# Prologue and tail rescheduling of a three-layer GRU graph kernel: split layer norm across Vector and Scalar engines, reordered state and weight preparation

A Trainium2 kernel in raw Bass, reviewed for correctness before it was run.

## The reference

~~~python
import numpy as np
import jax
import jax.numpy as jnp
def _softmax(x, axis=-1):
    return jax.nn.softmax(x, axis=axis)
def _gelu(x):
    return jax.nn.gelu(x, approximate=True)
def _silu(x):
    return jax.nn.silu(x)
def _sigmoid(x):
    return jax.nn.sigmoid(x)
def _layernorm(x, axis=-1, eps=1e-05):
    m = jnp.mean(x, axis=axis, keepdims=True)
    v = jnp.var(x, axis=axis, keepdims=True)
    return (x - m) / jnp.sqrt(v + eps)
def _scatter_add(tgt, idx, src, axis=0):
    return tgt.at[idx].add(src)
def _segment_sum(src, seg, n):
    return jax.ops.segment_sum(src, seg, n)
kernel_name = 'mk_adj_preln_d1_adj_r2_cc79fe'
def setup_inputs(seed: int=0):
    np.random.seed(seed)
    _w = jnp.asarray
    def _rec_inputs():
        import jax
        import jax.numpy as jnp
        _gk = jax.random.key(seed)
        x = -0.0002928 + 1 * jax.random.normal(jax.random.fold_in(_gk, 1), (64, 128, 128), jnp.float32)
        _a = jax.random.bernoulli(jax.random.fold_in(_gk, 2), 0.0625, (64, 128, 128))
        adj = _a.astype(jnp.int32)
        return (x, adj)
    x, adj = _rec_inputs()
    def _L0_gnn_setup():
        import jax, jax.numpy as jnp
        import numpy as np
        OUT = 128
        NUM_LAYERS = 3
        def _gru_cell(inp, h, w_ih, w_hh, b_ih, b_hh):
            gi = inp @ w_ih.T + b_ih
            gh = h @ w_hh.T + b_hh
            i_r, i_z, i_n = jnp.split(gi, 3, axis=-1)
            h_r, h_z, h_n = jnp.split(gh, 3, axis=-1)
            r = jax.nn.sigmoid(i_r + h_r)
            z = jax.nn.sigmoid(i_z + h_z)
            n = jnp.tanh(i_n + r * h_n)
            return (1.0 - z) * n + z * h
        key = jax.random.key(seed)
        ks = jax.random.split(key, 8)
        B, N, D = (32, 256, 128)
        x = jax.random.normal(ks[0], (B, N, D), dtype=jnp.float32)
        adj = jax.random.randint(ks[1], (B, N, N), 0, 2, dtype=jnp.int32)
        s = 1.0 / np.sqrt(OUT)
        weight = jax.random.uniform(ks[2], (NUM_LAYERS, OUT, OUT), jnp.float32, -s, s)
        w_ih = jax.random.uniform(ks[3], (3 * OUT, OUT), jnp.float32, -s, s)
        w_hh = jax.random.uniform(ks[4], (3 * OUT, OUT), jnp.float32, -s, s)
        b_ih = jax.random.uniform(ks[5], (3 * OUT,), jnp.float32, -s, s)
        b_hh = jax.random.uniform(ks[6], (3 * OUT,), jnp.float32, -s, s)
        return {'x': x, 'adj': adj, 'weight': weight, 'w_ih': w_ih, 'w_hh': w_hh, 'b_ih': b_ih, 'b_hh': b_hh}
    _L0_gnn_all = _L0_gnn_setup()
    _L0_gnn_in = {k: v for k, v in _L0_gnn_all.items() if k in ('weight', 'w_ih', 'w_hh', 'b_ih', 'b_hh')}
    del _L0_gnn_all
    return {'x': x, 'adj': adj, 'L0_gnn_weight': _L0_gnn_in['weight'], 'L0_gnn_w_ih': _L0_gnn_in['w_ih'], 'L0_gnn_w_hh': _L0_gnn_in['w_hh'], 'L0_gnn_b_ih': _L0_gnn_in['b_ih'], 'L0_gnn_b_hh': _L0_gnn_in['b_hh']}
def reference(x, adj, L0_gnn_weight, L0_gnn_w_ih, L0_gnn_w_hh, L0_gnn_b_ih, L0_gnn_b_hh):
    import jax
    import jax.numpy as jnp
    def _L0_gnn_ref(x, adj, weight, w_ih, w_hh, b_ih, b_hh):
        import jax, jax.numpy as jnp
        import numpy as np
        OUT = 128
        NUM_LAYERS = 3
        def _gru_cell(inp, h, w_ih, w_hh, b_ih, b_hh):
            gi = inp @ w_ih.T + b_ih
            gh = h @ w_hh.T + b_hh
            i_r, i_z, i_n = jnp.split(gi, 3, axis=-1)
            h_r, h_z, h_n = jnp.split(gh, 3, axis=-1)
            r = jax.nn.sigmoid(i_r + h_r)
            z = jax.nn.sigmoid(i_z + h_z)
            n = jnp.tanh(i_n + r * h_n)
            return (1.0 - z) * n + z * h
        A = (adj != 0).astype(x.dtype)
        h = x
        L = weight.shape[0]
        for i in range(L):
            m = jnp.einsum('bnd,de->bne', h, weight[i])
            aggr = jnp.einsum('bst,bsd->btd', A, m)
            h = _gru_cell(aggr, h, w_ih, w_hh, b_ih, b_hh)
        return h
    h = jnp.maximum(_layernorm(x, axis=-1), 0.0)
    x = x + _L0_gnn_ref(h, adj, L0_gnn_weight, L0_gnn_w_ih, L0_gnn_w_hh, L0_gnn_b_ih, L0_gnn_b_hh)
    return x
_drawn_inputs = setup_inputs
def setup_inputs(seed=0):
    import zlib
    import numpy as np
    out = dict(_drawn_inputs(seed))
    spreads = {}
    factors = {}
    for name, (base, spread) in spreads.items():
        noise = np.random.default_rng([zlib.crc32(name.encode()), seed]).standard_normal(out[name].shape)
        drawn = base * np.exp(spread * noise) if base else spread * noise
        out[name] = jnp.asarray(drawn.astype(out[name].dtype))
    for name, factor in factors.items():
        out[name] = (out[name] * factor).astype(out[name].dtype)
    return out
~~~

## The kernel before

This version passed the check below.

~~~python
from contextlib import ExitStack
import concourse.bass as bass
from concourse import mybir
def gnn_residual_kernel(nc, x, adj, weight, w_ih, w_hh, b_ih, b_hh, out):
    f32, f32r, i32 = mybir.dt.float32, mybir.dt.float32r, mybir.dt.int32
    ALU = mybir.AluOpType
    ACT = mybir.ActivationFunctionType
    B, N, D = x.shape
    L = weight.shape[0]
    P = 128
    assert N == P and D == P and L == 3
    PER = 4
    COLS = PER * N
    GROUPS = B // PER
    EPS = 1e-5
    order = [(0, 0), (0, 1), (0, 2), (1, 0), (1, 1), (0, 3), (2, 0), (1, 2), (2, 1)]
    for i in range(4, GROUPS - 2):
        order += [(l, i - l) for l in range(L)]
    F = GROUPS - 1
    order += [(0, F - 1), (1, F - 2), (0, F), (2, F - 3), (1, F - 1), (1, F), (2, F - 2), (2, F - 1), (2, F)]
    STEPS = len(order)
    at = {s: n for n, s in enumerate(order)}
    assert STEPS == L * GROUPS
    def transpose_slot(n):
        l, g = order[n]
        made = at[(l - 1, g)] if l else max(g - 3, -2)
        return max(n - 2, made + 2)
    def aggregate_slot(n):
        return max(transpose_slot(n) if order[n][0] else 0, n - 1)
    FIRST = 3 * L + 2
    RING = 3
    PERIOD = 2 * L
    ROUNDS = (STEPS - 10 - FIRST) // PERIOD
    AFTER = FIRST + ROUNDS * PERIOD
    LAST = STEPS + 2
    x_v = x.rearrange("b n d -> n b d")
    adj_v = adj.rearrange("b s t -> s b t")
    out_v = out.rearrange("b n d -> n b d")
    ctx = ExitStack()
    with ctx:
        def sb(name, shape, dt=f32):
            return ctx.enter_context(nc.sbuf_tensor(name, shape, dt))
        def sem(name):
            return ctx.enter_context(nc.semaphore(name))
        def layer_sems(name):
            return [sem(f"{name}_{l}") for l in range(L)]
        x_all = sb("x_all", [P, B * D])
        mask_all = sb("mask_all", [P, B * N])
        adj_raw = [sb(f"adj_raw{p}", [P, PER, N], i32) for p in range(2)]
        out_rows = [sb(f"out_rows{p}", [P, PER, D]) for p in range(2)]
        ident = sb("ident", [P, P])
        w_nat = sb("w_nat", [P, L, P])
        wih_nat = sb("wih_nat", [P, 3, P])
        whh_nat = sb("whh_nat", [P, 3, P])
        wT = sb("wT", [P, L, P])
        wihT = sb("wihT", [P, 3 * P])
        v_hi = [sb(f"v_hi{l}", [P, 3 * P], f32r) for l in range(L)]
        v_lo = [sb(f"v_lo{l}", [P, 3 * P], f32r) for l in range(L)]
        whh_hi = sb("whh_hi", [P, 3 * P], f32r)
        whh_lo = sb("whh_lo", [P, 3 * P], f32r)
        bi = sb("bi", [P, 3])
        bh = sb("bh", [P, 3])
        b_rz = sb("b_rz", [P, 2])
        half_power = sb("half_power", [P, PER])
        warm = sb("warm", [P, PER])
        stats = [sb(f"stats{p}", [P, PER, 6]) for p in range(2)]
        mean_var = [sb(f"mean_var{p}", [P, PER, 2]) for p in range(2)]
        var_eps = [sb(f"var_eps{p}", [P, PER]) for p in range(2)]
        rstd = [sb(f"rstd{p}", [P, PER]) for p in range(2)]
        relu_nat = [sb(f"relu_nat{p}", [P, COLS]) for p in range(2)]
        nat = [sb(f"nat{k}", [P, COLS]) for k in range(RING)]
        g_hi = [sb(f"g_hi{k}", [P, COLS], f32r) for k in range(RING)]
        g_lo = [sb(f"g_lo{k}", [P, COLS], f32r) for k in range(RING)]
        r_sb = [sb(f"r{k}", [P, COLS]) for k in range(RING)]
        z_sb = [sb(f"z{k}", [P, COLS]) for k in range(RING)]
        rh = [sb(f"rh{k}", [P, COLS]) for k in range(RING)]
        n_sb = [sb(f"n{k}", [P, COLS]) for k in range(RING)]
        zd = [sb(f"zd{k}", [P, COLS]) for k in range(RING)]
        h = [[sb(f"h{l}_{p}", [P, COLS]) for p in range(2)] for l in range(L + 1)]
        h_hi = [[sb(f"h_hi{l}_{p}", [P, COLS], f32r) for p in range(2)] for l in range(L)]
        h_lo = [[sb(f"h_lo{l}_{p}", [P, COLS], f32r) for p in range(2)] for l in range(L)]
        h_spare = sb("h_spare", [P, COLS])
        def bank(name):
            return ctx.enter_context(nc.psum_tensor(name, [P, COLS], f32))
        ps_t = [bank("ps_t0"), bank("ps_t1")]
        ps_out, ps_g, ps_hn, ps_r, ps_in, ps_z = (bank(f"ps_{b}") for b in ("out", "g", "hn", "r", "in", "z"))
        ps_whhT, ps_wihT, ps_wT, ps_v = ps_hn, ps_r, ps_in, [ps_z, ps_out, ps_out]
        x_loaded = [sem(f"x_loaded{p}") for p in range(2)]
        adj_loaded = [sem(f"adj_loaded{p}") for p in range(2)]
        stored = [sem(f"stored{p}") for p in range(2)]
        w_loaded, wih_loaded, whh_loaded, b_loaded = sem("w_loaded"), sem("wih_loaded"), sem("whh_loaded"), sem("b_loaded")
        ident_zero, ident_ready, power_ready = sem("ident_zero"), sem("ident_ready"), sem("power_ready")
        wT_made, wihT_made, whhT_made, v_made = sem("wT_made"), sem("wihT_made"), sem("whhT_made"), sem("v_made")
        wT_ready, wihT_ready, bias_ready = sem("wT_ready"), sem("wihT_ready"), sem("bias_ready")
        weights_hi, weights_lo = sem("weights_hi"), sem("weights_lo")
        bn_done, stats_done, var_done, rstd_done = sem("bn_done"), sem("stats_done"), sem("var_done"), sem("rstd_done")
        normed_done, relu_done, mask_done, h0_done = sem("normed_done"), sem("relu_done"), sem("mask_done"), sem("h0_done")
        transposed = layer_sems("transposed")
        nat_done = layer_sems("nat_done")
        h_hi_done, h_lo_done = layer_sems("h_hi_done"), layer_sems("h_lo_done")
        aggregated = layer_sems("aggregated")
        g_hi_done, g_lo_done = layer_sems("g_hi_done"), layer_sems("g_lo_done")
        hn_made, r_made, in_made, z_made = (layer_sems(s) for s in ("hn_made", "r_made", "in_made", "z_made"))
        r_done, z_done, rh_done, pre_done = (layer_sems(s) for s in ("r_done", "z_done", "rh_done", "pre_done"))
        n_done, diff_done, zd_done, h_done = (layer_sems(s) for s in ("n_done", "diff_done", "zd_done", "h_done"))
        out_transposed, out_ready = sem("out_transposed"), sem("out_ready")
        class Step:
            def __init__(self, n, it):
                self.n, self.l, self.g0 = n, *order[n]
                self.it = it
                self.g = self.g0 + 2 * it
                self.parity = self.g0 % 2
                self.pair = self.g0 // 2 + it
                self.in_loop = not isinstance(it, int)
                self.ring = n % RING
            def user(self):
                return [Step(self.n - RING, self.it)] if self.n >= RING else []
            def before(self):
                return Step(self.n - 1, self.it) if self.n else None
        def prepared(s, it, stage, when):
            def time(n):
                if n == s:
                    return "own"
                return "early" if stage == "transpose" and aggregate_slot(n) == s else "late"
            slot_of = transpose_slot if stage == "transpose" else aggregate_slot
            return [Step(n, it) for n in range(max(s - 3, 0), min(s + 6, STEPS)) if slot_of(n) == s and time(n) == when]
        def transposed_before(st):
            return Step(st.n - 2, st.it) if st.n >= 2 else None
        def first_steps(s, it, lead, done):
            n = s + lead
            return [Step(n, it)] if n < STEPS and order[n][0] == 0 and order[n][1] >= done else []
        def run_slots(eng, slot):
            for s in range(FIRST):
                slot(s, 0)
            with eng.Fori(0, ROUNDS) as it:
                for s in range(FIRST, FIRST + PERIOD):
                    slot(s, it)
            for s in range(AFTER, LAST):
                slot(s, 0)
        SPARE = [(1, 2), (2, GROUPS - 1)]
        def state(l, st):
            return h_spare if (l, st.g0) in SPARE and not st.in_loop else h[l][st.parity]
        def gates(s, it):
            return [Step(s, it)] if 0 <= s < STEPS else []
        def soon(st):
            return not st.in_loop and any(n.l == st.l + 1 and n.g0 == st.g0 for n in prepared(st.n + 2, 0, "transpose", "early"))
        FINAL = Step(STEPS - 1, 0)
        HALVES = [slice(k * COLS // 2, (k + 1) * COLS // 2) for k in range(2)]
        Z_BANKS, OUT_BANKS = [ps_z, ps_g], [ps_hn, ps_in]
        V_TAKEN = {1: 1, 3: 2}
        EARLY = [Step(at[(0, g)], 0) for g in range(3)]
        block = ctx.enter_context(nc.Block())
        @block.sync
        def _(sp):
            def load(g, p):
                sp.dma_start(x_all[:, bass.ts(g, COLS)].rearrange("n (b d) -> n b d", d=D),
                             x_v[:, bass.ts(g, PER), :]).then_inc(x_loaded[p], 16)
                sp.dma_start(adj_raw[p][:, :, :], adj_v[:, bass.ts(g, PER), :]).then_inc(adj_loaded[p], 16)
            def load_after(g, p):
                sp.wait_ge(stats_done, g + 1)
                sp.wait_ge(mask_done, g + 1)
                load(g + 2, p)
            def store(g, p):
                sp.wait_ge(out_ready, g + 1)
                sp.dma_start(out_v[:, bass.ts(g, PER), :], out_rows[p][:, :, :]).then_inc(stored[p], 16)
            STORES_BEHIND = 4
            for p in range(2):
                load(p, p)
            for g in range(STORES_BEHIND):
                load_after(g, g % 2)
            with sp.Fori(0, (GROUPS - 2 - STORES_BEHIND) // 2) as it:
                for p in range(2):
                    load_after(2 * it + (STORES_BEHIND + p), p)
                    store(2 * it + p, p)
            for g in range(GROUPS - 2 - STORES_BEHIND, GROUPS - 1):
                store(g, g % 2)
            for k in range(2):
                graphs = slice(k * PER // 2, (k + 1) * PER // 2)
                sp.wait_ge(out_ready, GROUPS + k)
                sp.dma_start(out_v[:, (GROUPS - 1) * PER + graphs.start:(GROUPS - 1) * PER + graphs.stop, :],
                             out_rows[1][:, graphs, :]).then_inc(stored[1], 16)
            sp.wait_ge(stored[0], 16 * (GROUPS // 2))
            sp.wait_ge(stored[1], 16 * (GROUPS // 2 + 1))
        @block.gpsimd
        def _(pool):
            pool.memset(ident[:, :], 0.0).then_inc(ident_zero, 1)
            pool.memset(half_power[:, :], -0.5).then_inc(power_ready, 1)
            pool.wait_ge(ident_zero, 1)
            pool.affine_select(out=ident[:, :], in_=ident[:, :], compare_op=ALU.not_equal, fill=1.0, base=0,
                               pattern=[[-1, P]], channel_multiplier=1).then_inc(ident_ready, 1)
            pool.wait_ge(power_ready, 1)
            def inverse_deviation(st):
                pool.wait_ge(var_done, st.g + 1)
                pool.tensor_tensor(rstd[st.parity][:, :], var_eps[st.parity][:, :], half_power[:, :], ALU.pow) \
                    .then_inc(rstd_done, 1)
            def first_state(st):
                pool.wait_ge(h_lo_done[0], st.g + 1)
                if st.g0 >= 2 or st.in_loop:
                    pool.wait_ge(diff_done[0], st.g - 1)
                pool.tensor_tensor(h[0][st.parity][:, :], h_hi[0][st.parity][:, :].bitcast(f32),
                                   h_lo[0][st.parity][:, :].bitcast(f32), ALU.add).then_inc(h0_done, 1)
            def difference(st):
                pool.wait_ge(n_done[st.l], st.g + 1)
                if st.l == 0:
                    pool.wait_ge(h0_done, st.g + 1)
                for last in st.user():
                    pool.wait_ge(h_done[last.l], last.g + 1)
                pool.tensor_tensor(zd[st.ring][:, :], state(st.l, st)[:, :], n_sb[st.ring][:, :], ALU.subtract) \
                    .then_inc(diff_done[st.l], 1)
            def update(st):
                pool.wait_ge(z_done[st.l], st.g + 1)
                pool.wait_ge(diff_done[st.l], st.g + 1)
                pool.tensor_tensor(zd[st.ring][:, :], z_sb[st.ring][:, :], zd[st.ring][:, :], ALU.mult) \
                    .then_inc(zd_done[st.l], 1)
            def state_lo(st):
                pool.wait_ge(h_hi_done[st.l + 1], st.g + 1)
                pool.tensor_tensor(h_lo[st.l + 1][st.parity][:, :], state(st.l + 1, st)[:, :],
                                   h_hi[st.l + 1][st.parity][:, :].bitcast(f32), ALU.subtract) \
                    .then_inc(h_lo_done[st.l + 1], 1)
            def slot(s, it):
                if s == 0:
                    for st in EARLY:
                        inverse_deviation(st)
                for st in gates(s - 1, it):
                    if st.n != FINAL.n:
                        difference(st)
                        update(st)
                for st in gates(s - 2, it):
                    if st.l < L - 1:
                        state_lo(st)
                for when in ("own", "early", "late"):
                    for st in prepared(s, it, "transpose", when):
                        if st.l == 0:
                            first_state(st)
                for st in first_steps(s, it, 4, 3):
                    inverse_deviation(st)
            run_slots(pool, slot)
        @block.scalar
        def _(act):
            act.dma_start(w_nat[:, :, :], weight.rearrange("l d e -> d l e")).then_inc(w_loaded, 16)
            act.dma_start(wih_nat[:, :, :], w_ih.rearrange("(c p) e -> p c e", p=P)).then_inc(wih_loaded, 16)
            act.dma_start(whh_nat[:, :, :], w_hh.rearrange("(c p) e -> p c e", p=P)).then_inc(whh_loaded, 16)
            with nc.allow_non_contiguous_dma(reason="two columns of biases"):
                act.dma_start(bi[:, :], b_ih.rearrange("(c p) -> p c", p=P)).then_inc(b_loaded, 16)
                act.dma_start(bh[:, :], b_hh.rearrange("(c p) -> p c", p=P)).then_inc(b_loaded, 16)
            act.wait_ge(power_ready, 1)
            act.activation(warm[:, :], half_power[:, :], ACT.Sigmoid)
            act.wait_ge(wT_made, 1)
            act.copy(wT[:, :, :].rearrange("p l d -> p (l d)"), ps_wT[:, 0:L * P]).then_inc(wT_ready, 1)
            act.wait_ge(wihT_made, 1)
            act.copy(wihT[:, :], ps_wihT[:, 0:3 * P]).then_inc(wihT_ready, 1)
            act.wait_ge(whhT_made, 1)
            act.copy(whh_hi[:, :], ps_whhT[:, 0:3 * P]).then_inc(weights_hi, 1)
            def v_part_hi(l):
                act.wait_ge(v_made, l + 1)
                act.copy(v_hi[l][:, :], ps_v[l][:, 0:3 * P]).then_inc(weights_hi, 1)
            def take_transposed(st):
                act.wait_ge(transposed[st.l], st.g + 1)
                if st.l == 0:
                    if st.g0 >= 2 or st.in_loop:
                        act.wait_ge(z_made[0], st.g - 1)
                        act.wait_ge(h0_done, st.g - 1)
                    act.copy(h_hi[0][st.parity][:, :], ps_t[st.n % 2][:, :]).then_inc(h_hi_done[0], 1)
                else:
                    for last in st.user():
                        act.wait_ge(aggregated[last.l], last.g + 1)
                    act.copy(nat[st.ring][:, :], ps_t[st.n % 2][:, :]).then_inc(nat_done[st.l], 1)
            def aggregate_hi(st):
                act.wait_ge(aggregated[st.l], st.g + 1)
                for last in st.user():
                    act.wait_ge(z_made[last.l], last.g + 1)
                act.copy(g_hi[st.ring][:, :], ps_g[:, :]).then_inc(g_hi_done[st.l], 1)
            def reset_gate(st):
                act.wait_ge(r_made[st.l], st.g + 1)
                for last in st.user():
                    act.wait_ge(rh_done[last.l], last.g + 1)
                act.activation(r_sb[st.ring][:, :], ps_r[:, :], ACT.Sigmoid, bias=b_rz[:, 0:1]).then_inc(r_done[st.l], 1)
            def update_gate(st):
                act.wait_ge(z_made[st.l], st.g + 1)
                for last in st.user():
                    act.wait_ge(zd_done[last.l], last.g + 1)
                act.activation(z_sb[st.ring][:, :], ps_z[:, :], ACT.Sigmoid, bias=b_rz[:, 1:2]).then_inc(z_done[st.l], 1)
            def final_update_gate(st):
                for k, cols in enumerate(HALVES):
                    act.wait_ge(z_made[st.l], st.g + 1 + k)
                    act.activation(z_sb[st.ring][:, cols], Z_BANKS[k][:, cols], ACT.Sigmoid, bias=b_rz[:, 1:2]) \
                        .then_inc(z_done[st.l], 1)
            def candidate(st):
                act.wait_ge(pre_done[st.l], st.g + 1)
                for last in st.user():
                    act.wait_ge(h_done[last.l], last.g + 1)
                act.activation(n_sb[st.ring][:, :], rh[st.ring][:, :], ACT.Tanh, bias=bi[:, 2:3]).then_inc(n_done[st.l], 1)
            def state_hi(st):
                act.wait_ge(h_done[st.l], st.g + 1)
                if st.g0 >= 2 or st.in_loop:
                    act.wait_ge(z_made[st.l + 1], st.g - 1)
                act.copy(h_hi[st.l + 1][st.parity][:, :], state(st.l + 1, st)[:, :]).then_inc(h_hi_done[st.l + 1], 1)
            def slot(s, it):
                for when in ("own", "early"):
                    for st in prepared(s, it, "transpose", when):
                        if s or when == "own":
                            take_transposed(st)
                for st in gates(s - 1, it):
                    if st.n == FINAL.n:
                        final_update_gate(st)
                    else:
                        update_gate(st)
                for st in prepared(s, it, "aggregate", "own"):
                    aggregate_hi(st)
                if s == 0:
                    v_part_hi(0)
                    act.wait_ge(bias_ready, 1)
                for st in gates(s, it):
                    reset_gate(st)
                if s == 0:
                    for st in prepared(s, it, "transpose", "early"):
                        take_transposed(st)
                for st in prepared(s, it, "aggregate", "late"):
                    aggregate_hi(st)
                for st in prepared(s, it, "transpose", "late"):
                    take_transposed(st)
                for st in gates(s, it):
                    candidate(st)
                for st in gates(s - 1, it):
                    if st.l < L - 1:
                        state_hi(st)
                if s in V_TAKEN:
                    v_part_hi(V_TAKEN[s])
            run_slots(act, slot)
        @block.vector
        def _(dve):
            def row_statistics(st):
                dve.wait_ge(x_loaded[st.parity], 16 * (st.pair + 1))
                for b in range(PER):
                    ins = dve.bn_stats(stats[st.parity][:, b, :], x_all[:, bass.ds(st.g * COLS + b * D, D)])
                ins.then_inc(bn_done, 1)
            def mask(st):
                dve.wait_ge(adj_loaded[st.parity], 16 * (st.pair + 1))
                if st.in_loop:
                    dve.wait_ge(bn_done, st.g + 1)
                dve.tensor_scalar(mask_all[:, bass.ts(st.g, COLS)],
                                  adj_raw[st.parity][:, :, :].rearrange("s b t -> s (b t)"),
                                  0, None, ALU.not_equal).then_inc(mask_done, 1)
            def aggregate_statistics(st):
                if not st.in_loop:
                    dve.wait_ge(bn_done, st.g + 1)
                for b in range(PER):
                    ins = dve.bn_aggr(mean_var[st.parity][:, b, :], stats[st.parity][:, b, :])
                ins.then_inc(stats_done, 1)
                dve.wait_ge(stats_done, st.g + 1)
                dve.tensor_scalar(var_eps[st.parity][:, :], mean_var[st.parity][:, :, 1], EPS, None, ALU.add) \
                    .then_inc(var_done, 1)
            def normalise(st):
                rows = relu_nat[st.parity]
                dve.wait_ge(rstd_done, st.g + 1)
                if st.g0 >= 2 or st.in_loop:
                    dve.wait_ge(aggregated[0], st.g - 1)
                    dve.wait_ge(transposed[0], st.g - 1)
                for b in range(PER):
                    ins = dve.tensor_scalar(rows[:, b * D:(b + 1) * D], x_all[:, bass.ds(st.g * COLS + b * D, D)],
                                            mean_var[st.parity][:, b, 0:1], rstd[st.parity][:, b:b + 1],
                                            ALU.subtract, ALU.mult)
                ins.then_inc(normed_done, 1)
                dve.wait_ge(normed_done, st.g + 1)
                dve.tensor_scalar(rows[:, :], rows[:, :], 0.0, None, ALU.max).then_inc(relu_done, 1)
            def first_state_lo(st):
                dve.wait_ge(h_hi_done[0], st.g + 1)
                if st.g0 >= 2 or st.in_loop:
                    dve.wait_ge(h0_done, st.g - 1)
                dve.tensor_tensor(h_lo[0][st.parity][:, :], ps_t[st.n % 2][:, :], h_hi[0][st.parity][:, :].bitcast(f32),
                                  ALU.subtract).then_inc(h_lo_done[0], 1)
            def aggregate_lo(st):
                dve.wait_ge(g_hi_done[st.l], st.g + 1)
                dve.tensor_tensor(g_lo[st.ring][:, :], ps_g[:, :], g_hi[st.ring][:, :].bitcast(f32), ALU.subtract) \
                    .then_inc(g_lo_done[st.l], 1)
            def reset_product(st):
                dve.wait_ge(hn_made[st.l], st.g + 1)
                dve.wait_ge(r_done[st.l], st.g + 1)
                for last in st.user():
                    dve.wait_ge(n_done[last.l], last.g + 1)
                dve.scalar_tensor_tensor(out=rh[st.ring][:, :], in0=ps_hn[:, :], scalar=bh[:, 2:3], in1=r_sb[st.ring][:, :],
                                         op0=ALU.add, op1=ALU.mult).then_inc(rh_done[st.l], 1)
            def candidate_input(st):
                dve.wait_ge(in_made[st.l], st.g + 1)
                dve.wait_ge(rh_done[st.l], st.g + 1)
                dve.tensor_tensor(rh[st.ring][:, :], ps_in[:, :], rh[st.ring][:, :], ALU.add).then_inc(pre_done[st.l], 1)
            def new_state(st):
                dve.wait_ge(zd_done[st.l], st.g + 1)
                if st.l < L - 1 and st.g0 >= 2 and not st.in_loop and (st.l + 1, st.g0) not in SPARE:
                    dve.wait_ge(diff_done[st.l + 1], st.g - 1)
                dve.tensor_tensor(state(st.l + 1, st)[:, :], n_sb[st.ring][:, :], zd[st.ring][:, :], ALU.add) \
                    .then_inc(h_done[st.l], 1)
            def final_new_state(st):
                dve.wait_ge(n_done[st.l], st.g + 1)
                dve.tensor_tensor(zd[st.ring][:, :], state(st.l, st)[:, :], n_sb[st.ring][:, :], ALU.subtract) \
                    .then_inc(diff_done[st.l], 1)
                dve.wait_ge(diff_done[st.l], st.g + 1)
                for k, cols in enumerate(HALVES):
                    dve.wait_ge(z_done[st.l], st.g + 1 + k)
                    dve.tensor_tensor(zd[st.ring][:, cols], z_sb[st.ring][:, cols], zd[st.ring][:, cols], ALU.mult) \
                        .then_inc(zd_done[st.l], 1)
                    dve.wait_ge(zd_done[st.l], st.g + 1 + k)
                    dve.tensor_tensor(h[L][st.parity][:, cols], n_sb[st.ring][:, cols], zd[st.ring][:, cols], ALU.add) \
                        .then_inc(h_done[st.l], 1)
            def final_residual(st):
                dve.wait_ge(stored[st.parity], 16 * st.pair)
                rows = out_rows[st.parity][:, :, :].rearrange("n b d -> n (b d)")
                for k, cols in enumerate(HALVES):
                    dve.wait_ge(out_transposed, st.g + 1 + k)
                    dve.tensor_tensor(rows[:, cols], OUT_BANKS[k][:, cols],
                                      x_all[:, st.g * COLS + cols.start:st.g * COLS + cols.stop], ALU.add) \
                        .then_inc(out_ready, 1)
            def residual(st):
                dve.wait_ge(out_transposed, st.g + 1)
                if st.g0 >= 2 or st.in_loop:
                    dve.wait_ge(stored[st.parity], 16 * st.pair)
                dve.tensor_tensor(out_rows[st.parity][:, :, :].rearrange("n b d -> n (b d)"), ps_out[:, :],
                                  x_all[:, bass.ts(st.g, COLS)], ALU.add).then_inc(out_ready, 1)
            row_statistics(EARLY[0])
            aggregate_statistics(EARLY[0])
            mask(EARLY[0])
            normalise(EARLY[0])
            row_statistics(EARLY[1])
            aggregate_statistics(EARLY[1])
            def v_part_lo(l):
                dve.wait_ge(weights_hi, l + 2)
                dve.tensor_tensor(v_lo[l][:, :], ps_v[l][:, 0:3 * P], v_hi[l][:, :].bitcast(f32), ALU.subtract) \
                    .then_inc(weights_lo, 1)
            def slot(s, it):
                def first_states_lo(when):
                    for st in prepared(s, it, "transpose", when):
                        if st.l == 0:
                            first_state_lo(st)
                first_states_lo("own")
                if s == 0:
                    dve.wait_ge(weights_hi, 1)
                    dve.tensor_tensor(whh_lo[:, :], ps_whhT[:, 0:3 * P], whh_hi[:, :].bitcast(f32), ALU.subtract) \
                        .then_inc(weights_lo, 1)
                for st in prepared(s, it, "aggregate", "own"):
                    aggregate_lo(st)
                if s == 0:
                    v_part_lo(0)
                    normalise(EARLY[1])
                    dve.wait_ge(b_loaded, 32)
                    dve.tensor_tensor(b_rz[:, :], bi[:, 0:2], bh[:, 0:2], ALU.add).then_inc(bias_ready, 1)
                    mask(EARLY[1])
                    row_statistics(EARLY[2])
                    aggregate_statistics(EARLY[2])
                    mask(EARLY[2])
                    normalise(EARLY[2])
                for st in first_steps(s, it, 4, 3):
                    row_statistics(st)
                    mask(st)
                    aggregate_statistics(st)
                for st in first_steps(s, it, 3, 3):
                    normalise(st)
                if s == FINAL.n:
                    residual(Step(s - 2, it))
                for st in gates(s, it):
                    reset_product(st)
                for st in gates(s - 1, it):
                    if soon(st):
                        new_state(st)
                first_states_lo("early")
                for st in prepared(s, it, "aggregate", "late"):
                    aggregate_lo(st)
                for st in gates(s, it):
                    candidate_input(st)
                first_states_lo("late")
                for st in gates(s - 1, it):
                    if st.n == FINAL.n:
                        final_new_state(st)
                    elif not soon(st):
                        new_state(st)
                for st in gates(s - 2, it):
                    if st.n == FINAL.n:
                        final_residual(st)
                    elif st.l == L - 1 and s != FINAL.n:
                        residual(st)
                if s in V_TAKEN:
                    v_part_lo(V_TAKEN[s])
            run_slots(dve, slot)
        @block.tensor
        def _(pe):
            def transpose4(dst, src):
                for b in range(PER):
                    ins = pe.transpose(dst[:, b * P:(b + 1) * P], src[:, b * P:(b + 1) * P], ident[:, :])
                return ins
            def transpose_state(st):
                if st.l == 0:
                    src = relu_nat[st.parity]
                    pe.wait_ge(relu_done, st.g + 1)
                else:
                    src = state(st.l, st)
                    pe.wait_ge(h_done[st.l - 1], st.g + 1)
                last = transposed_before(st)
                if last and last.l == 0:
                    pe.wait_ge(h_lo_done[0], last.g + 1)
                elif last:
                    pe.wait_ge(nat_done[last.l], last.g + 1)
                transpose4(ps_t[st.n % 2], src).then_inc(transposed[st.l], 1)
            def transpose_out(st):
                pe.wait_ge(h_done[L - 1], st.g + 1)
                if st.g0 or st.in_loop:
                    pe.wait_ge(out_ready, st.g)
                transpose4(ps_out, h[L][st.parity]).then_inc(out_transposed, 1)
            def final_transpose_out(st):
                for k, cols in enumerate(HALVES):
                    pe.wait_ge(h_done[L - 1], st.g + 1 + k)
                    for b in range(cols.start, cols.stop, P):
                        ins = pe.transpose(OUT_BANKS[k][:, b:b + P], h[L][st.parity][:, b:b + P], ident[:, :])
                    ins.then_inc(out_transposed, 1)
            def aggregate(st):
                if st.l == 0:
                    rows = relu_nat[st.parity]
                    pe.wait_ge(relu_done, st.g + 1)
                    pe.wait_ge(mask_done, st.g + 1)
                else:
                    rows = nat[st.ring]
                    pe.wait_ge(nat_done[st.l], st.g + 1)
                last = st.before()
                if last:
                    pe.wait_ge(g_lo_done[last.l], last.g + 1)
                for b in range(PER):
                    cols = slice(b * P, (b + 1) * P)
                    ins = pe.matmul(ps_g[:, cols], rows[:, cols], mask_all[:, bass.ds(st.g * COLS + b * N, N)],
                                    start=True, stop=True)
                ins.then_inc(aggregated[st.l], 1)
            def product(ps, w_hi, w_lo, gate, a_hi, a_lo, start, stop, cols=slice(0, COLS)):
                rows = slice(gate * P, (gate + 1) * P)
                pe.matmul(ps[:, cols], w_hi[:, rows], a_hi[:, cols], start=start, stop=False)
                pe.matmul(ps[:, cols], w_hi[:, rows], a_lo[:, cols], start=False, stop=False)
                return pe.matmul(ps[:, cols], w_lo[:, rows], a_hi[:, cols], start=False, stop=stop)
            def state_part(st, ps, gate, stop, **part):
                return product(ps, whh_hi, whh_lo, gate, h_hi[st.l][st.parity], h_lo[st.l][st.parity], True, stop, **part)
            def aggregate_part(st, ps, gate, start, **part):
                return product(ps, v_hi[st.l], v_lo[st.l], gate, g_hi[st.ring], g_lo[st.ring], start, True, **part)
            def hidden_candidate(st):
                pe.wait_ge(h_hi_done[st.l], st.g + 1)
                pe.wait_ge(h_lo_done[st.l], st.g + 1)
                last = st.before()
                if last:
                    pe.wait_ge(rh_done[last.l], last.g + 1)
                state_part(st, ps_hn, 2, True).then_inc(hn_made[st.l], 1)
            def reset(st):
                pe.wait_ge(h_hi_done[st.l], st.g + 1)
                pe.wait_ge(h_lo_done[st.l], st.g + 1)
                last = st.before()
                if last:
                    pe.wait_ge(r_done[last.l], last.g + 1)
                state_part(st, ps_r, 0, False)
                pe.wait_ge(g_hi_done[st.l], st.g + 1)
                pe.wait_ge(g_lo_done[st.l], st.g + 1)
                if st.g0 == 0 and not st.in_loop:
                    pe.wait_ge(weights_lo, st.l + 2)
                aggregate_part(st, ps_r, 0, False).then_inc(r_made[st.l], 1)
            def input_candidate(st):
                last = st.before()
                if last:
                    pe.wait_ge(pre_done[last.l], last.g + 1)
                aggregate_part(st, ps_in, 2, True).then_inc(in_made[st.l], 1)
            def update(st):
                last = st.before()
                if last:
                    pe.wait_ge(z_done[last.l], last.g + 1)
                for ps, cols in zip(Z_BANKS, HALVES) if st.n == FINAL.n else [(ps_z, slice(0, COLS))]:
                    state_part(st, ps, 1, False, cols=cols)
                    aggregate_part(st, ps, 1, False, cols=cols).then_inc(z_made[st.l], 1)
            def keep_busy(n):
                for _ in range(n):
                    pe.matmul(ps_g[:, 0:P], ident[:, :], ident[:, :], start=True, stop=True)
            pe.wait_ge(ident_ready, 1)
            keep_busy(12)
            pe.wait_ge(w_loaded, 16)
            for l in range(L):
                ins = pe.transpose(ps_wT[:, l * P:(l + 1) * P], w_nat[:, l, :], ident[:, :])
            ins.then_inc(wT_made, 1)
            pe.wait_ge(wih_loaded, 16)
            for c in range(3):
                ins = pe.transpose(ps_wihT[:, c * P:(c + 1) * P], wih_nat[:, c, :], ident[:, :])
            ins.then_inc(wihT_made, 1)
            pe.wait_ge(whh_loaded, 16)
            for c in range(3):
                ins = pe.transpose(ps_whhT[:, c * P:(c + 1) * P], whh_nat[:, c, :], ident[:, :])
            ins.then_inc(whhT_made, 1)
            def make_v(l):
                if l == 0:
                    pe.wait_ge(wT_ready, 1)
                    pe.wait_ge(wihT_ready, 1)
                if l == 2:
                    pe.wait_ge(weights_lo, 3)
                pe.matmul(ps_v[l][:, 0:3 * P], wT[:, l, :], wihT[:, :], start=True, stop=True).then_inc(v_made, 1)
            def slot(s, it):
                def transposes(when):
                    for st in prepared(s, it, "transpose", when):
                        transpose_state(st)
                def aggregates(when):
                    for st in prepared(s, it, "aggregate", when):
                        aggregate(st)
                transposes("own")
                if s == 0:
                    aggregates("own")
                    make_v(0)
                    pe.wait_ge(weights_lo, 1)
                if s != FINAL.n:
                    for st in gates(s, it):
                        hidden_candidate(st)
                if s:
                    aggregates("own")
                    transposes("early")
                for st in gates(s, it):
                    reset(st)
                if s == FINAL.n:
                    transpose_out(Step(s - 2, it))
                    hidden_candidate(FINAL)
                if s == 0:
                    transposes("early")
                aggregates("late")
                transposes("late")
                for st in gates(s - 2, it):
                    if st.n == FINAL.n:
                        final_transpose_out(st)
                    elif st.l == L - 1 and s != FINAL.n:
                        transpose_out(st)
                for st in gates(s, it):
                    input_candidate(st)
                    update(st)
                if s == 0:
                    make_v(1)
                if s == 2:
                    make_v(2)
            run_slots(pe, slot)
_INS = ["x", "adj", "L0_gnn_weight", "L0_gnn_w_ih", "L0_gnn_w_hh", "L0_gnn_b_ih", "L0_gnn_b_hh"]
_OUTS = [((64, 128, 128), "float32")]
def kernel(**inputs):
    import numpy as _np
    import concourse.bacc as _bacc
    from concourse import mybir as _mybir
    from concourse.bass_utils import run_bass_kernel_spmd as _run
    nc = _bacc.Bacc("TRN2", target_bir_lowering=False, num_devices=1)
    arrays, args = {}, []
    for name in _INS:
        a = _np.ascontiguousarray(inputs[name])
        arrays[f"in_{name}_dram"] = a
        args.append(nc.dram_tensor(f"in_{name}_dram", a.shape, _mybir.dt.from_np(a.dtype), kind="ExternalInput").ap())
    for i, (shape, dtype) in enumerate(_OUTS):
        dt = _mybir.dt.from_np(_np.dtype(dtype))
        args.append(nc.dram_tensor(f"out_{i}_dram", shape, dt, kind="ExternalOutput").ap())
    gnn_residual_kernel(nc, *args)
    r = _run(nc, [arrays], core_ids=[0])
    return r.results[0]["out_0_dram"]
~~~

## The change

The change shortens the start and end of the pipeline. Layer norm becomes relu(x − mean) followed by one multiplication with a broadcast reciprocal deviation, and the centring of groups 1 and 2 moves to the Scalar engine as a Relu activation with a negated mean as bias. The bias loads move to the sync queue, and parts 1 and 2 of the fused layer weights are taken, and part 2 is made, in other slots. Where a state is wanted early, its high part is copied one slot later on the Scalar engine, while the Vector engine computes the candidate input and the new state before the next aggregate's low part.

~~~diff
--- before.py
+++ after.py
@@ -61,8 +61,9 @@
         bi = sb("bi", [P, 3])
         bh = sb("bh", [P, 3])
         b_rz = sb("b_rz", [P, 2])
         half_power = sb("half_power", [P, PER])
+        minus_mean = [sb(f"minus_mean{p}", [P, PER]) for p in range(2)]
         warm = sb("warm", [P, PER])
         stats = [sb(f"stats{p}", [P, PER, 6]) for p in range(2)]
         mean_var = [sb(f"mean_var{p}", [P, PER, 2]) for p in range(2)]
         var_eps = [sb(f"var_eps{p}", [P, PER]) for p in range(2)]
@@ -93,9 +94,10 @@
         wT_made, wihT_made, whhT_made, v_made = sem("wT_made"), sem("wihT_made"), sem("whhT_made"), sem("v_made")
         wT_ready, wihT_ready, bias_ready = sem("wT_ready"), sem("wihT_ready"), sem("bias_ready")
         weights_hi, weights_lo = sem("weights_hi"), sem("weights_lo")
         bn_done, stats_done, var_done, rstd_done = sem("bn_done"), sem("stats_done"), sem("var_done"), sem("rstd_done")
-        normed_done, relu_done, mask_done, h0_done = sem("normed_done"), sem("relu_done"), sem("mask_done"), sem("h0_done")
+        mean_negated = sem("mean_negated")
+        centred, relu_done, mask_done, h0_done = sem("centred"), sem("relu_done"), sem("mask_done"), sem("h0_done")
         transposed = layer_sems("transposed")
         nat_done = layer_sems("nat_done")
         h_hi_done, h_lo_done = layer_sems("h_hi_done"), layer_sems("h_lo_done")
         aggregated = layer_sems("aggregated")
@@ -146,9 +148,10 @@
             return not st.in_loop and any(n.l == st.l + 1 and n.g0 == st.g0 for n in prepared(st.n + 2, 0, "transpose", "early"))
         FINAL = Step(STEPS - 1, 0)
         HALVES = [slice(k * COLS // 2, (k + 1) * COLS // 2) for k in range(2)]
         Z_BANKS, OUT_BANKS = [ps_z, ps_g], [ps_hn, ps_in]
-        V_TAKEN = {1: 1, 3: 2}
+        V_MADE = {0: 1, 3: 2}
+        V_TAKEN = {2: 1, 4: 2}
         EARLY = [Step(at[(0, g)], 0) for g in range(3)]
         block = ctx.enter_context(nc.Block())
         @block.sync
         def _(sp):
@@ -165,8 +168,11 @@
                 sp.dma_start(out_v[:, bass.ts(g, PER), :], out_rows[p][:, :, :]).then_inc(stored[p], 16)
             STORES_BEHIND = 4
             for p in range(2):
                 load(p, p)
+            with nc.allow_non_contiguous_dma(reason="columns of biases"):
+                sp.dma_start(bi[:, :], b_ih.rearrange("(c p) -> p c", p=P)).then_inc(b_loaded, 16)
+                sp.dma_start(bh[:, :], b_hh.rearrange("(c p) -> p c", p=P)).then_inc(b_loaded, 16)
             for g in range(STORES_BEHIND):
                 load_after(g, g % 2)
             with sp.Fori(0, (GROUPS - 2 - STORES_BEHIND) // 2) as it:
                 for p in range(2):
@@ -239,11 +245,8 @@
         def _(act):
             act.dma_start(w_nat[:, :, :], weight.rearrange("l d e -> d l e")).then_inc(w_loaded, 16)
             act.dma_start(wih_nat[:, :, :], w_ih.rearrange("(c p) e -> p c e", p=P)).then_inc(wih_loaded, 16)
             act.dma_start(whh_nat[:, :, :], w_hh.rearrange("(c p) e -> p c e", p=P)).then_inc(whh_loaded, 16)
-            with nc.allow_non_contiguous_dma(reason="two columns of biases"):
-                act.dma_start(bi[:, :], b_ih.rearrange("(c p) -> p c", p=P)).then_inc(b_loaded, 16)
-                act.dma_start(bh[:, :], b_hh.rearrange("(c p) -> p c", p=P)).then_inc(b_loaded, 16)
             act.wait_ge(power_ready, 1)
             act.activation(warm[:, :], half_power[:, :], ACT.Sigmoid)
             act.wait_ge(wT_made, 1)
             act.copy(wT[:, :, :].rearrange("p l d -> p (l d)"), ps_wT[:, 0:L * P]).then_inc(wT_ready, 1)
@@ -253,8 +256,18 @@
             act.copy(whh_hi[:, :], ps_whhT[:, 0:3 * P]).then_inc(weights_hi, 1)
             def v_part_hi(l):
                 act.wait_ge(v_made, l + 1)
                 act.copy(v_hi[l][:, :], ps_v[l][:, 0:3 * P]).then_inc(weights_hi, 1)
+            def centre(st):
+                act.wait_ge(mean_negated, st.g)
+                if st.g0 >= 2:
+                    act.wait_ge(aggregated[0], st.g - 1)
+                    act.wait_ge(transposed[0], st.g - 1)
+                for b in range(PER):
+                    ins = act.activation(relu_nat[st.parity][:, b * D:(b + 1) * D],
+                                         x_all[:, st.g * COLS + b * D:st.g * COLS + (b + 1) * D], ACT.Relu,
+                                         bias=minus_mean[st.parity][:, b:b + 1])
+                ins.then_inc(centred, 1)
             def take_transposed(st):
                 act.wait_ge(transposed[st.l], st.g + 1)
                 if st.l == 0:
                     if st.g0 >= 2 or st.in_loop:
@@ -299,8 +312,11 @@
                 for when in ("own", "early"):
                     for st in prepared(s, it, "transpose", when):
                         if s or when == "own":
                             take_transposed(st)
+                for st in gates(s - 2, it):
+                    if soon(st):
+                        state_hi(st)
                 for st in gates(s - 1, it):
                     if st.n == FINAL.n:
                         final_update_gate(st)
                     else:
@@ -308,22 +324,25 @@
                 for st in prepared(s, it, "aggregate", "own"):
                     aggregate_hi(st)
                 if s == 0:
                     v_part_hi(0)
+                    centre(EARLY[1])
                     act.wait_ge(bias_ready, 1)
                 for st in gates(s, it):
                     reset_gate(st)
                 if s == 0:
                     for st in prepared(s, it, "transpose", "early"):
                         take_transposed(st)
                 for st in prepared(s, it, "aggregate", "late"):
                     aggregate_hi(st)
+                if s == 0:
+                    centre(EARLY[2])
                 for st in prepared(s, it, "transpose", "late"):
                     take_transposed(st)
                 for st in gates(s, it):
                     candidate(st)
                 for st in gates(s - 1, it):
-                    if st.l < L - 1:
+                    if st.l < L - 1 and not soon(st):
                         state_hi(st)
                 if s in V_TAKEN:
                     v_part_hi(V_TAKEN[s])
             run_slots(act, slot)
@@ -349,21 +368,26 @@
                 ins.then_inc(stats_done, 1)
                 dve.wait_ge(stats_done, st.g + 1)
                 dve.tensor_scalar(var_eps[st.parity][:, :], mean_var[st.parity][:, :, 1], EPS, None, ALU.add) \
                     .then_inc(var_done, 1)
-            def normalise(st):
-                rows = relu_nat[st.parity]
-                dve.wait_ge(rstd_done, st.g + 1)
+            def negate_mean(st):
+                dve.tensor_scalar(minus_mean[st.parity][:, :], mean_var[st.parity][:, :, 0], -1.0, None, ALU.mult) \
+                    .then_inc(mean_negated, 1)
+            def centre(st):
                 if st.g0 >= 2 or st.in_loop:
                     dve.wait_ge(aggregated[0], st.g - 1)
                     dve.wait_ge(transposed[0], st.g - 1)
                 for b in range(PER):
-                    ins = dve.tensor_scalar(rows[:, b * D:(b + 1) * D], x_all[:, bass.ds(st.g * COLS + b * D, D)],
-                                            mean_var[st.parity][:, b, 0:1], rstd[st.parity][:, b:b + 1],
-                                            ALU.subtract, ALU.mult)
-                ins.then_inc(normed_done, 1)
-                dve.wait_ge(normed_done, st.g + 1)
-                dve.tensor_scalar(rows[:, :], rows[:, :], 0.0, None, ALU.max).then_inc(relu_done, 1)
+                    ins = dve.tensor_scalar(relu_nat[st.parity][:, b * D:(b + 1) * D],
+                                            x_all[:, bass.ds(st.g * COLS + b * D, D)],
+                                            mean_var[st.parity][:, b, 0:1], 0.0, ALU.subtract, ALU.max)
+                ins.then_inc(centred, 1)
+            def scale(st):
+                rows = relu_nat[st.parity][:, :].rearrange("n (b d) -> n b d", d=D)
+                dve.wait_ge(centred, st.g + 1)
+                dve.wait_ge(rstd_done, st.g + 1)
+                dve.tensor_tensor(rows, rows, rstd[st.parity][:, :].unsqueeze(2).broadcast_to([P, PER, D]), ALU.mult) \
+                    .then_inc(relu_done, 1)
             def first_state_lo(st):
                 dve.wait_ge(h_hi_done[0], st.g + 1)
                 if st.g0 >= 2 or st.in_loop:
                     dve.wait_ge(h0_done, st.g - 1)
@@ -417,12 +441,14 @@
                 dve.tensor_tensor(out_rows[st.parity][:, :, :].rearrange("n b d -> n (b d)"), ps_out[:, :],
                                   x_all[:, bass.ts(st.g, COLS)], ALU.add).then_inc(out_ready, 1)
             row_statistics(EARLY[0])
             aggregate_statistics(EARLY[0])
+            centre(EARLY[0])
             mask(EARLY[0])
-            normalise(EARLY[0])
+            scale(EARLY[0])
             row_statistics(EARLY[1])
             aggregate_statistics(EARLY[1])
+            negate_mean(EARLY[1])
             def v_part_lo(l):
                 dve.wait_ge(weights_hi, l + 2)
                 dve.tensor_tensor(v_lo[l][:, :], ps_v[l][:, 0:3 * P], v_hi[l][:, :].bitcast(f32), ALU.subtract) \
                     .then_inc(weights_lo, 1)
@@ -430,43 +456,49 @@
                 def first_states_lo(when):
                     for st in prepared(s, it, "transpose", when):
                         if st.l == 0:
                             first_state_lo(st)
-                first_states_lo("own")
                 if s == 0:
                     dve.wait_ge(weights_hi, 1)
                     dve.tensor_tensor(whh_lo[:, :], ps_whhT[:, 0:3 * P], whh_hi[:, :].bitcast(f32), ALU.subtract) \
                         .then_inc(weights_lo, 1)
+                first_states_lo("own")
                 for st in prepared(s, it, "aggregate", "own"):
                     aggregate_lo(st)
                 if s == 0:
                     v_part_lo(0)
-                    normalise(EARLY[1])
                     dve.wait_ge(b_loaded, 32)
                     dve.tensor_tensor(b_rz[:, :], bi[:, 0:2], bh[:, 0:2], ALU.add).then_inc(bias_ready, 1)
+                    scale(EARLY[1])
                     mask(EARLY[1])
                     row_statistics(EARLY[2])
-                    aggregate_statistics(EARLY[2])
-                    mask(EARLY[2])
-                    normalise(EARLY[2])
                 for st in first_steps(s, it, 4, 3):
                     row_statistics(st)
                     mask(st)
                     aggregate_statistics(st)
                 for st in first_steps(s, it, 3, 3):
-                    normalise(st)
+                    centre(st)
+                    scale(st)
                 if s == FINAL.n:
                     residual(Step(s - 2, it))
                 for st in gates(s, it):
                     reset_product(st)
-                for st in gates(s - 1, it):
-                    if soon(st):
-                        new_state(st)
                 first_states_lo("early")
+                if s == 0:
+                    aggregate_statistics(EARLY[2])
+                    negate_mean(EARLY[2])
+                    mask(EARLY[2])
+                hurry = [st for st in gates(s - 1, it) if soon(st)]
+                if hurry:
+                    candidate_input(Step(s, it))
+                    new_state(hurry[0])
                 for st in prepared(s, it, "aggregate", "late"):
                     aggregate_lo(st)
-                for st in gates(s, it):
-                    candidate_input(st)
+                if not hurry:
+                    for st in gates(s, it):
+                        candidate_input(st)
+                if s == 0:
+                    scale(EARLY[2])
                 first_states_lo("late")
                 for st in gates(s - 1, it):
                     if st.n == FINAL.n:
                         final_new_state(st)
@@ -569,9 +601,9 @@
             def keep_busy(n):
                 for _ in range(n):
                     pe.matmul(ps_g[:, 0:P], ident[:, :], ident[:, :], start=True, stop=True)
             pe.wait_ge(ident_ready, 1)
-            keep_busy(12)
+            keep_busy(8)
             pe.wait_ge(w_loaded, 16)
             for l in range(L):
                 ins = pe.transpose(ps_wT[:, l * P:(l + 1) * P], w_nat[:, l, :], ident[:, :])
             ins.then_inc(wT_made, 1)
@@ -624,12 +656,10 @@
                         transpose_out(st)
                 for st in gates(s, it):
                     input_candidate(st)
                     update(st)
-                if s == 0:
-                    make_v(1)
-                if s == 2:
-                    make_v(2)
+                if s in V_MADE:
+                    make_v(V_MADE[s])
             run_slots(pe, slot)
 _INS = ["x", "adj", "L0_gnn_weight", "L0_gnn_w_ih", "L0_gnn_w_hh", "L0_gnn_b_ih", "L0_gnn_b_hh"]
 _OUTS = [((64, 128, 128), "float32")]
 def kernel(**inputs):
~~~

## The check

The check is the build for the chip, then a run in the instruction-level simulator with its race detector on. The run must end, and the outputs must be finite and agree with the reference within bounds. The ways it can end:

A. it passes
B. a data race: two accesses to the same memory (SBUF, PSUM or DRAM) that nothing orders, a PSUM bank conflict among them
C. a semaphore race: a wait that different increments can meet, or an increment or clear that is not ordered with a wait and can change what the wait sees
D. deadlock or hang: instructions wait on each other for ever, whether the build finds the cycle, the simulator stops, or the run times out
E. NaN or inf turns up in an output or on the way
F. wrong values: finite, but they differ from the reference by more than the check allows
G. a read of memory that was never written or still holds another tile's data, or an access out of bounds
H. the build refuses the kernel: no space, an operand or instruction that the hardware rules do not allow, or a check of the builder such as low-precision accumulation
I. the chip stops the program with an error

## The review, before the run

With B = 64 there are 16 groups and 48 steps. The loop covers slots 11 to 34, four trips of six. `soon` holds for steps 0, 1, 3, 41, 43 and 44 only, and never inside the loop because of `not st.in_loop`.

**`centred`, now incremented by two engines.**
- Vector raises it to 1 for group 0. Scalar's first increment needs `mean_negated` ≥ 1, which Vector raises only after `scale(EARLY[0])` has waited for 1.
- Scalar's second increment needs `mean_negated` ≥ 2, which comes after `scale(EARLY[1])` has waited for 2.
- Vector's next increment (group 3, slot 2) follows `scale(EARLY[2])`, which waits for 3.
- Every increment is therefore ordered against every wait. The index in `act.wait_ge(mean_negated, st.g)` is right: groups 1 and 2 wait for 1 and 2.

**`relu_nat`.**
- Group 1 is the first use of buffer 1.
- Group 2 reuses buffer 0 after `aggregated[0]` ≥ 1 and `transposed[0]` ≥ 1.
- Group 3 on Vector waits for 2 and 2.
- PE reads only after `relu_done`, which only `scale` raises.

**Statistics buffers.**
- `minus_mean` is written once per parity and read after its semaphore.
- `var_eps[0]` is rewritten for group 2 after `scale(EARLY[0])` saw `rstd_done` ≥ 1.
- Pool rewrites `rstd[0]` only after `var_done` ≥ 3, later in Vector order than that scale.
- Scalar's read of `x_all` is ordered through Vector's `x_loaded` wait and `mean_negated`.

**Slot 0 deadlock.**
- Pool starts with three `inverse_deviation` calls. The third now waits for statistics that Vector computes after `reset_product(0)` and `first_state_lo(1)`. Neither needs `h0_done` (g0 < 2), so there is no cycle.
- `scale(EARLY[1])` needs Scalar's `centre(EARLY[1])`, which precedes the `bias_ready` wait.
- `scale(EARLY[2])` needs `aggregate_hi(1)`, which PE can feed because `relu_done` and `mask_done` are already 2.

**The `hurry` path (slots 1, 2, 4, 42, 44, 45).**
- `candidate_input(s)` now precedes `aggregate_lo(s+1)`. PE reaches `input_candidate(s)` after `aggregate(s+1)`, which waits for `g_lo_done` of step s, raised in slot s−1. No cycle.
- At slot 44 PE first does `transpose_out(42)`, needing `h_done[2]` ≥ 13 and `out_ready` ≥ 12, both from earlier slots.
- `if not hurry` prevents a second call.

**Delayed `state_hi`.**
- Each step is copied exactly once: at s−2 if soon, otherwise at s−1. In slot 3 the order is group 1, then group 2, so `h_hi_done[1]` counts in group order.
- Pool's `state_lo` was already in slot s−2, and hidden products come one slot later.
- `h[1][1]` is rewritten by step 5 after `diff_done[1]` ≥ 2. Pool raises that after `state_lo(1)`, which waited for the copy.
- `h[2][0]` is rewritten by step 7 after `diff_done[2]` ≥ 1, which follows `state_lo(3)` in the same way.

**Weights and PSUM.**
- `make_v(1)` writes `ps_out` in slot 0 and it is taken in slot 2. Step 3 waits for `weights_lo` ≥ 3.
- `make_v(2)` in slot 3 waits for the same 3, so the bank is free. It is taken in slot 4, and step 6 waits for 4.
- The first `transpose_out` is in slot 8.
- `whh_lo` is still the first `weights_lo` increment, guarding `ps_hn`.

**Biases.** Two DMAs give 32, Vector waits for 32, and Scalar reads `bi` and `b_rz` after `bias_ready`.

**Space.** About 186 KiB per partition and about 90 semaphores both fit.

**Numerics.** The reciprocal deviation is positive, so max(x − mean, 0)·rstd equals the old result up to rounding. Relu is in every activation table set, as the Trainium skill's "ScalarE: Activation LUTs" says.

**Least trusted place:** `rstd[...].unsqueeze(2).broadcast_to([P, PER, D])` as an operand, together with a pointer scalar followed by an immediate in `centre`. Both are forms the earlier version did not use. The shapes agree ([128, 4, 128]) and the in-place patterns are identical, so the only exposure is the builder.

A 87%, B 3%, C 2%, D 2%, E 0.5%, F 1%, G 0.5%, H 3.5%, I 0.5%

Forecast: A

## The result

The version passed the check.

## Why

The version passed, and the code closes each of the risky places.

**One counter raised by two engines.** `centred` goes 1 (Vector, group 0), 2 and 3 (Scalar, groups 1 and 2), then 4 onward (Vector).
- Scalar may start group 1 only after `act.wait_ge(mean_negated, st.g)` sees 1. Vector raises that after `scale(EARLY[0])` has seen `centred` at 1.
- `mean_negated` reaches 2 after `scale(EARLY[1])` has seen 2.
- Vector's group 3 increment follows `scale(EARLY[2])`, which waits for 3.

Group 0 is never negated, so `st.g` is the right threshold. With `st.g + 1`, group 1 would wait for the second increment, which stands on Vector behind `scale(EARLY[1])`, and that scale waits for group 1's `centred`.

**`relu_nat` crosses engines.** `dve.wait_ge(centred, st.g + 1)` in `scale` orders Scalar's write before Vector's in-place multiply. `relu_done` orders that multiply before PE. Waiting on `rstd_done` alone would have left the two engines racing for groups 1 and 2. Buffer reuse is held by the waits on `aggregated[0]` and `transposed[0]` in both `centre` functions.

**Slot 0.** In Scalar's order `centre(EARLY[1])` stands before `act.wait_ge(bias_ready, 1)`. In Vector's order the bias sum stands before `scale(EARLY[1])`. Had both pairs been reversed, Scalar would wait for the bias sum while Vector, in the scale ahead of it, waited for `centred`.

**The hurry slots, 1, 2, 4, 42, 44 and 45.** `candidate_input(s)` now precedes `aggregate_lo(s+1)`. It needs PE's `input_candidate(s)`, which follows `aggregate(s+1)` on PE. That aggregate waits for `g_lo_done` of step s, raised one slot earlier. `if not hurry` keeps the sum from being added twice and `pre_done` from being raised twice.

**The postponed state copy.** Each state is copied once, by `soon(st)` at s−2 or by `not soon(st)` at s−1.
- In slot 3 step 1 is copied before step 2, and in slot 5 step 3 before step 4, so `h_hi_done` counts in group order.
- The copy at s−2 stands ahead of `update_gate` for s−1. Its `h_done` was raised in Vector's slot s−1, so it does not depend on that gate.
- The state buffer is overwritten only after `diff_done`. Pool raises that after `state_lo`, which waited for the copy.

**Weights.** `V_TAKEN = {2: 1, 4: 2}` finishes each part one or two slots before its first user, which is step 3 or step 6. If part 1 were taken in slot 3, Vector's `reset_product(3)` would stand before `v_part_lo(1)`. PE's `reset` for step 3 would wait for `weights_lo` at 3, Vector would wait for `r_done`, and neither could go on. `make_v(2)` reuses `ps_out` only after `weights_lo` has reached 3.

**Numerics.** The reciprocal deviation is positive, so clamping before scaling gives the same result up to rounding.

The pass shows that the builder took the broadcast operand and the mixed pointer and immediate scalars. It does not show which waits are needed, since no run left one out, nor that the new order is faster. The slips above were not run.

## On a chip

A simulator pass leaves open whether the new order saves time on a chip, and how exactly ScalarE evaluates the new Relu pass there. The Trainium skill's "ScalarE: Activation LUTs" puts relu in every table set with a tight error budget, so neither a new table load nor a visible error is expected; no chip run is shown.

## The review in hindsight

The forecast was right. Two steps decided it: counting `centred` and `mean_negated` with real values for groups 0 to 3 across both engines, and tracing the hurry slots back to "`g_lo_done` of step s, raised in slot s−1".

Listing the steps for which `soon` holds also paid off, because it confined the new orders to unrolled slots.

One closure was incomplete. For the delayed `state_hi` the review checked single execution, group order and buffer reuse. It did not say that the copy stands ahead of `update_gate` in Scalar's order, where a late `h_done` could have held up the gate that Pool and Vector need. The line `for st in gates(s - 2, it):` placed before the `gates(s - 1, it)` loop shows this, and the answer is that Vector raises that `h_done` in slot s−1.

The place named as least trusted, the broadcast operand, was a fair residual, since the printed code does not settle whether the builder takes it.

## What to carry to other kernels

When work guarded by one semaphore is divided between two engines, write out every increment in order and show that no wait can be met by different increments and that none that is not ordered with a wait can change what the wait sees. When an instruction moves within one engine's order, list what it waits for and what now stands behind it, and check that the first does not depend on the second. When a call is split between two slots by a predicate, enumerate the steps that satisfy it and confirm that each runs once and in counter order.
